# A change to a kernel

A Trainium2 kernel in raw Bass. Each change is traced through the code before it is run; then its result is given, and at the end why.

## The inputs

From the reference program:

~~~python
kernel_name = 'mk_adj_resnorm_d4_adj_256_762a5c'
~~~

The reference program's inputs, by name, type and shape:

~~~text
x: float32 [2708, 256]
adj: float32 [2708, 2708]
L0_gnn_gat_W: float32 [3, 256, 256]
L0_gnn_gat_a: float32 [3, 512, 1]
L0_gnn_edge_Wih: float32 [768, 256]
L0_gnn_edge_Whh: float32 [768, 256]
L0_gnn_edge_bih: float32 [768]
L0_gnn_edge_bhh: float32 [768]
L0_gnn_node_Wih: float32 [768, 256]
L0_gnn_node_Whh: float32 [768, 256]
L0_gnn_node_bih: float32 [768]
L0_gnn_node_bhh: float32 [768]
L1_gnn_W: float32 [256, 256]
L1_gnn_b: float32 [256]
L2_gnn_W: float32 [2, 256, 128]
L2_gnn_a: float32 [2, 256, 1]
L3_gnn_W: float32 [256, 256]
L3_gnn_a_src: float32 [4, 64]
L3_gnn_a_dst: float32 [4, 64]
L3_gnn_bias: float32 [256]
~~~

## The kernel

This version passes the check below. Parts that the changes do not touch are left out, as marked.

~~~python
from contextlib import ExitStack, contextmanager
import numpy as np
import concourse.bass as bass
from concourse import mybir
F32 = mybir.dt.float32
BF16 = mybir.dt.bfloat16
ALU = mybir.AluOpType
ACT = mybir.ActivationFunctionType
AX_X = mybir.AxisListType.X
RMAX = bass.bass_isa.ReduceOp.max
P = 128
N = 2708
D = 256
KD = D // P
T = -(-N // P)
TAIL = N - (T - 1) * P
RPC = 4
W = RPC * P
CH = -(-T // RPC)
WL = N - (CH - 1) * W
QUADS = T // 4
H0, H2, H3 = 3, 2, 4
C2, C3 = D // H2, D // H3
NEG = -1e30
EPS = 1e-5
SLOPE = 0.2
class Unit:
    def __init__(self, c, last, n, tile, slot, k, diag, end):
        self.c, self.last, self.n, self.tile, self.slot, self.k, self.diag, self.end = c, last, n, tile, slot, k, diag, end
        self.q = slot % 2
        self.kp = TAIL if (isinstance(tile, int) and tile == T - 1) else P
        self.w = WL if last else W
        self.rows = [P] * RPC if not last else [P, TAIL]
        uses = 6 if slot < 2 else 5
        per = 32 if last else 16
        self.loaded = 16 * uses * c + per * (k + 1)
        self.loaded1 = 16 * (uses * c + k + 1)
        self.first = last or (isinstance(k, int) and k == 0)
    def slot_free(self):
        return self.n + 3 if (self.first and self.slot < 2) else self.n + 1
def sweep_chunks(eng, body):
    with eng.Fori(0, CH - 1) as c:
        body(c, False)
    body(CH - 1, True)
def sweep_units(eng, c, last, step):
# ... lines 46 to 74 left out
def tile_pairs(eng, step, links=None, chain=None):
    with eng.Fori(0, T // 2 - 1) as g:
        with (chain.loop(g, T // 2 - 1, 2 * links) if chain else ExitStack()):
            for q in range(2):
                step(g * 2 + q, q, P)
    for q in range(2):
        ins = step(T - 2 + q, q, P if q == 0 else TAIL)
    return ins
class Chain:
    def __init__(self, eng, sem):
        self.eng, self.sem, self.base, self.local = eng, sem, 0, 0
    def __call__(self, ins):
        ins.then_inc(self.sem, 1)
        self.local += 1
        self.eng.wait_ge(self.sem, self.base + self.local)
    @contextmanager
    def loop(self, turn, turns, links):
        before = self.base + self.local
# ... lines 93 to 96 left out
FULL = ((P, slice(0, T - 1)), (TAIL, slice(T - 1, T)))
def build(nc, x, adj, gat_W, gat_a, e_Wih, e_Whh, e_bih, e_bhh, n_Wih, n_Whh, n_bih, n_bhh,
          W1, b1, W2, a2, W3, a_src, a_dst, b3, out):
    V, S, G, PE = nc.vector, nc.scalar, nc.gpsimd, nc.tensor
    e_rows = nc.dram_tensor("e_rows", (H0, T * P), F32).ap()
    m_rows = nc.dram_tensor("m_rows", (H0, T * P), F32).ap()
    r2_rows = nc.dram_tensor("r2_rows", (H2, T * P), F32).ap()
# ... lines 104 to 110 stand in the diff
        def sb(*shape, dt=F32):
            n = int(np.prod(shape))
            words = n if dt == F32 else (n + 1) // 2
            a = arena[:, top[0]:top[0] + words]
            top[0] += words + words % 2
            assert top[0] <= ARENA, top[0]
            if dt != F32:
                a = a.bitcast(dt)
            if len(shape) > 1:
                names = "abcd"[:len(shape)]
                a = a.rearrange(f"p ({' '.join(names)}) -> p {' '.join(names)}", **dict(zip(names, shape)))
            return a
        def sem(name):
            return ctx.enter_context(nc.semaphore(name))
        ident = sb(P)
        noteye = sb(P)
        ones = sb(P)
        zrow = sb(W, dt=BF16)
        xnat = sb(T, D)
        dn = sb(T)
# ... lines 131 to 138 stand in the diff
        wcat3 = sb(KD, D + 2 * H3)
        w1T = sb(KD, D)
        b1_bc = sb(D)
# ... lines 142 to 144 left out
        rows_s = sb(P)
        smalls = sb(8, T * H3)
        sum_bc = sb(D)
# ... lines 148 to 154 stand in the diff
        a3_bc = sb(2, H3, C3)
        prod = sb(D * H0)
        w1n = sb(KD, D)
        top[0] = stage_base
# ... lines 159 to 171 left out
        top[0] = l0_base
# ... lines 173 to 176 left out
        top[0] = l0_base
# ... lines 178 to 182 left out
        top[0] = stage_base
# ... lines 184 to 187 left out
        top[0] = stage_base + T * (H0 * D + 2 * H0)
        sb(T, D)
        top[0] = l0_base
# ... lines 191 to 199 left out
        g_n = sb(D)
        g_d = sb(D)
        g_e = sb(D)
# ... lines 203 to 218 stand in the diff
        tmp = sb(T, D)
        tmp2 = sb(T, D)
        assert top[0] <= end_of_3
        def bank(i, n=1):
            return psum[:, i:i + n, :].rearrange("p b n -> p (b n)")
        psT = [bank(6), bank(7)]
        waits_seen = sem("waits_seen")
        loaded, x_again = sem("loaded"), sem("x_again")
# ... lines 227 to 239 stand in the diff
        mbc_in, c_arg = sem("mbc_in"), sem("c_arg")
        g_in, g_wps, g_wok = sem("g_in"), sem("g_wps"), sem("g_wok")
        g_staged, g_tps, g_tok, g_ready, g_pre, g_thok, g_tok2, g_nok = (
            sem(f"g_{s}") for s in ("staged", "tps", "tok", "ready", "pre", "thok", "tok2", "nok"))
        ln_var = [sem(f"ln_var{i}") for i in range(4)]
        ln_std = [sem(f"ln_std{i}") for i in range(4)]
        deg_in, deg_out = sem("deg_in"), sem("deg_out")
        h1_st, h1_ps, h1_ok, h1_mm, h1_done = (sem(f"h1_{s}") for s in ("st", "ps", "ok", "mm", "done"))
        cm_in = [sem(f"cm_in{i}") for i in range(2)]
# ... lines 249 to 258 stand in the diff
            barriers[name] = barriers.get(name, 0) + 1
            eng.drain().then_inc(stage_done, 1)
            eng.wait_ge(stage_done, 5 * barriers[name])
        def settle(eng):
            eng.sem_inc(waits_seen, 1)
        def load(eng, dst, src, s):
            eng.dma_start(dst, src).then_inc(s, 16)
# ... lines 266 to 268 left out
        def tl(a, t, nr):
            if isinstance(t, int):
                return a[0:nr, t, :]
            return a[0:nr, bass.ds(t, 1), :].rearrange("p a d -> p (a d)")
# ... lines 273 to 279 stand in the diff
                    "p (r d) -> p r d", r=RPC))
            V.tensor_copy(dst[:, c * RPC, :], acc[:, 0:width])
            return V.tensor_copy(dst[0:TAIL, c * RPC + 1, :], acc[0:TAIL, width:2 * width])
        def sp_blocks(sp, k):
            s = sw[k]
            def chunk(c, last):
                def step(u):
                    sp.wait_ge(s["transposed"], u.slot_free())
                    col = bass.ds(u.tile * P, u.kp)
                    if not last:
                        load(sp, blk_of(k)[:, u.slot, :, 0:u.kp],
                             adj[bass.ds(c * W, W), col].rearrange("(r p) n -> p r n", p=P), s["blk_in"][u.slot])
                    else:
                        for r, nr in enumerate(u.rows):
                            load(sp, blk_of(k)[0:nr, u.slot, r, 0:u.kp], adj[c * W + r * P:c * W + r * P + nr, col],
                                 s["blk_in"][u.slot])
# ... lines 296 to 299 left out
        def sp_rows(sp, k, dram, heads, bc):
            sp.wait_ge(rows[k][2], 1)
            load(sp, dram.rearrange("h (t p) -> (h t) p", p=P), rows_s[0:heads * T, :], rows[k][3])
            sp.wait_ge(rows[k][3], 16)
# ... lines 304 to 309 left out
        def _(sp):
# ... lines 311 to 326 left out
            diag = bass.AP(adj.tensor, 0, [[N + 1, P], [P * (N + 1), T - 1], [1, 1]])
            sp.dma_start(dn[:, 0:T - 1].unsqueeze(2), diag, allow_slow_non_contiguous=True).then_inc(loaded, 16)
            diag_tail = bass.AP(adj.tensor, (T - 1) * P * (N + 1), [[N + 1, TAIL], [1, 1]])
            sp.dma_start(dn[0:TAIL, T - 1:T], diag_tail, allow_slow_non_contiguous=True).then_inc(loaded, 16)
# ... lines 331 to 335 left out
            def row_tile(t, q, nr):
                sp.wait_ge(b_rowfree, t + 1)
                load(sp, arow[0:nr, q, :], adj[bass.ds(t * P, nr), :], b_in[q])
# ... lines 339 to 343 left out
            def chunk(c, last):
# ... lines 345 to 349 left out
                def step(u):
                    sp.wait_ge(s["transposed"], u.slot_free())
                    col = bass.ds(u.tile * P, u.kp)
                    if not last:
                        load(sp, blk[:, u.slot, :, 0:u.kp],
                             adj[bass.ds(c * W, W), col].rearrange("(r p) n -> p r n", p=P), s["blk_in"][u.slot])
                    else:
                        for r, nr in enumerate(u.rows):
                            load(sp, blk[0:nr, u.slot, r, 0:u.kp], adj[c * W + r * P:c * W + r * P + nr, col],
                                 s["blk_in"][u.slot])
# ... lines 360 to 386 left out
            def chunk3(c, last):
                w = WL if last else W
                def step(u):
                    sp.wait_ge(s["mask_ok"], u.slot_free())
                    load(sp, blk2[0:u.kp, u.slot].rearrange("p r n -> p (r n)")[:, 0:w],
                         adj[bass.ds(u.tile * P, u.kp), bass.ds(c * W, w)], s["blk_in"][u.slot])
# ... lines 393 to 397 left out
            sp.dma_start(out[(T - 1) * P:N, :], xnat[0:TAIL, T - 1, :]).then_inc(stored, 16)
            sp.wait_ge(stored, 32)
        def pool_diag(pool, k, what):
            s = sw[k]
            def chunk(c, last):
                nd = 4 if not last else 2
                def step(u):
                    if u.diag is None:
                        return
                    pool.wait_ge(s["blk_in"][u.slot], u.loaded)
                    r, nr = u.diag, u.rows[u.diag]
                    b = blk_of(k)[0:nr, u.slot, r, 0:nr]
                    mat = (noteye if what == ALU.mult else ident)[0:nr, 0:nr]
                    G.tensor_tensor(b, b, mat, what).then_inc(s["diag_ok"], 1)
# ... lines 412 to 419 left out
        def _(pool):
# ... lines 421 to 435 left out
            def row_tile(t, q, nr):
                pool.wait_ge(b_in[q], 8 * (t - q) + 16)
                b = arow[0:nr, q, bass.ds(t * P, nr)]
                G.tensor_tensor(b, b, noteye[0:nr, 0:nr], ALU.mult).then_inc(b_diag, 1)
# ... lines 440 to 443 left out
            def gate_tile(t, q, nr):
# ... lines 445 to 447 left out
                G.tensor_copy(st[0:nr, q, 2], tl(xnat, t, nr)).then_inc(g_staged, 1)
# ... lines 449 to 453 left out
            def maxima(i, heads):
                pool.wait_ge(cm_in[i], 1)
                G.partition_all_reduce(cmax[:, 0:heads], cpart[:, 0:heads], P, RMAX).then_inc(cm_ok[i], 1)
# ... lines 457 to 463 stand in the diff
            maxima(1, H3)
            s = sw["L3"]
            pool.sem_inc(s["mask_ok"], 4)
            def chunk3(c, last):
                w = WL if last else W
                def step(u):
                    pool.wait_ge(s["blk_in"][u.slot], u.loaded1)
                    pool.wait_ge(s["p_ok"], u.n * H3 + H3)
                    settle(pool)
                    G.tensor_scalar(msk[0:u.kp, u.q, 0:w], blk2[0:u.kp, u.slot].rearrange("p r n -> p (r n)")[:, 0:w],
                                    0.5, None, ALU.is_gt).then_inc(s["mask_ok"], 1)
# ... lines 475 to 478 left out
        def pe_project(pe, i, wcat, cols):
            staged, xt_ps, xt_ok, proj_ps, proj_ok = projs[i]
            pe.sem_inc(xt_ps, 2)
            def tile(t, q, nr):
# ... lines 483 to 488 left out
                for kk in range(KD):
                    for b, (lo, hi) in enumerate(splits(cols)):
                        last = PE.matmul(bank(2 * q + b)[0:nr, 0:hi - lo], xT[:, q, kk, 0:nr], wcat[:, kk, lo:hi],
# ... lines 492 to 497 stand in the diff
        def splits(cols):
            return [(0, cols)] if cols <= 512 else [(0, 512), (512, cols)]
        def pe_rows(k, src, heads):
            PE.transpose(bank(5)[0:heads * T, 0:P], src, ident[:, :]).then_inc(rows[k][1], 1)
        def transposes(pe, k, u, c, last):
            s = sw[k]
            if u.diag is None or k == "L1":
                pe.wait_ge(s["blk_in"][u.slot], u.loaded)
            else:
                pe.wait_ge(s["diag_ok"], (c * 4 + u.diag + 1))
# ... lines 508 to 511 left out
        def pe_sweep(pe, k, nbanks, psT_free, products, tr=True):
            s = sw[k]
            if tr:
                pe.sem_inc(s["transposed"], 4)
            pe.sem_inc(s["mm_done"], 2)
            def chunk(c, last):
                pe.wait_ge(s["acc_free"], c + 1)
# ... lines 519 to 524 left out
                def step(u):
                    products(u)
                sweep_ahead(pe, c, last, front, step)
            sweep_chunks(pe, chunk)
        def accumulate(u, mms):
            for i, (o, b, l, r) in enumerate(mms):
                ins = PE.matmul(o, l, r, start=False, stop=False, skip_group_check=True)
            return ins
        def unit_done(u, ins, s, nbanks):
            if u.end:
                for b in range(nbanks):
                    ins = PE.matmul(bank(b), zrow[0:1, 0:P], zrow[0:1, :], start=False, stop=True)
            ins.then_inc(s["mm_done"], 1)
        @block.tensor
        def _(pe):
            pe.wait_ge(const_ok, 1)
            pe.wait_ge(loaded, 16 * (2 + 4 * KD + 8))
# ... lines 542 to 545 left out
            ins.then_inc(w1T_ok, 1)
# ... lines 547 to 550 left out
            def free_A(u):
                pe.wait_ge(s["at_ok"], u.n + 1)
            def products_A(u):
                rhs_x = xnat[0:u.kp, u.tile, :] if isinstance(u.tile, int) else \
                    xnat[0:u.kp, bass.ds(u.tile, 1), :].rearrange("p a d -> p (a d)")
                pe.wait_ge(s["at_ok"], u.n + 3)
# ... lines 557 to 559 left out
                mms = []
# ... lines 561 to 572 left out
            def free_C(u):
                pe.wait_ge(s["p_ok"], u.n * H0 + H0)
            def products_C(u):
                for h in range(H0):
                    pe.wait_ge(s["p_ok"], 2 * H0 + u.n * H0 + h + 1)
                    rhs_h = hW[0:u.kp, bass.ds(u.tile, 1), h * D:(h + 1) * D].rearrange("p a d -> p (a d)")
                    mms = [(bank(0, 6)[0:nr, (r * H0 + h) * D:(r * H0 + h + 1) * D], (r * H0 + h) // 2,
# ... lines 580 to 598 left out
            pe.sem_inc(g_tps, 2)
            def gate_tile(t, q, nr):
# ... lines 601 to 609 left out
                for g in range(2):
# ... lines 611 to 613 left out
                    for kk in range(KD):
# ... lines 615 to 618 left out
                        ins = PE.matmul(nh[:, D:2 * D], Hh, wh[:, kk, 2 * D:3 * D], start=False, stop=kk == 1,
                                        skip_group_check=True)
# ... lines 621 to 623 left out
            stage_end(pe, "pe")
            s = sw["L1"]
            def free_1(u):
# ... lines 627 to 634 stand in the diff
            pe_sweep(pe, "L1", 2, free_1, products_1)
            stage_end(pe, "pe")
            pe.sem_inc(h1_ps, 2)
# ... lines 638 to 652 left out
            pe.wait_ge(fg_ok[0], 1)
            pe_rows("r2", smalls[:, 6, 0:H2 * T], H2)
            s2 = sw["L2"]
# ... lines 656 to 672 stand in the diff
            pe_sums(pe, 1)
            stage_end(pe, "pe")
            pe.wait_ge(fg_ok[1], 1)
# ... lines 676 to 698 stand in the diff
            def tile(t, q, nr):
                act.wait_ge(xt_ps, t + 1)
                settle(act)
                S.copy(xs[0:nr, q, :], tl(xnat, t, nr)).then_inc(staged, 1)
# ... lines 703 to 705 left out
            act.sem_inc(proj_ps, 2)
            tile_pairs(act, tile)
        def act_rows(act, k, heads):
            act.wait_ge(rows[k][1], 1)
            S.copy(rows_s[0:heads * T, :], bank(5)[0:heads * T, 0:P]).then_inc(rows[k][2], 1)
# ... lines 711 to 713 left out
        def act_copy_sweep(act, k, dst):
            s = sw[k]
            act.sem_inc(s["at_ok"], 2)
            def chunk(c, last):
                def step(u):
                    act.wait_ge(s["transposed"], u.n + 5)
                    act.wait_ge(s["mm_done"], u.n + 1)
# ... lines 721 to 736 stand in the diff
        @block.scalar
        def _(act):
            act.wait_ge(w1T_ok, 1)
            S.copy(w1T.rearrange("p k f -> p (k f)"), bank(4)[:, 0:KD * D])
            stage_end(act, "act")
            act_project(act, 0)
            stage_end(act, "act")
# ... lines 744 to 754 stand in the diff
                    settle(act)
                    S.activation(srow[0:nr, sl, :], srow[0:nr, sl, :], ACT.Exp, bias=col(negm, h, t, nr),
                                 accum_out=col(den, h, t, nr)).then_inc(b_exp, 1)
            tile_pairs(act, row_tile)
# ... lines 759 to 761 left out
            def chunk(c, last):
                def step(u):
                    act.wait_ge(c_arg, u.n + 2)
                    S.activation(E[0:u.kp, u.q, :, 0:u.w], E[0:u.kp, u.q, :, 0:u.w], ACT.Exp).then_inc(s["y_ok"], 1)
# ... lines 766 to 769 left out
            for i in range(4):
                for kk in range(KD):
                    for g0 in (0, 3):
                        act.wait_ge(g_wps, n + 1)
                        S.copy(g_wT[:, i, kk, g0 * P:(g0 + 3) * P], bank(n % 4)[:, 0:3 * P]).then_inc(g_wok, 1)
                        n += 1
            act.sem_inc(g_tok, 1)
            def gate_tile(t, q, nr):
                act.wait_ge(g_tps, t + 3)
                act.wait_ge(g_ready, 2 * t + 1)
                S.copy(sT[:, q].rearrange("p j k n -> p (j k) n")[:, :, 0:nr],
                       bank(4, 2)[:, 0:3 * D].rearrange("p (i n) -> p i n", n=P)[:, :, 0:nr]).then_inc(g_tok, 1)
                for g in range(2):
                    act.wait_ge(g_pre, 2 * t + g + 3)
                    S.activation(g_th[0:nr], g_rz[0:nr], ACT.Tanh, scale=0.5).then_inc(g_thok, 1)
                    act.wait_ge(g_tok2, 2 * t + g + 1)
                    S.activation(g_n[0:nr], g_t[0:nr], ACT.Tanh).then_inc(g_nok, 1)
            act.sem_inc(g_ready, 3)
# ... lines 788 to 795 left out
            def tile1(t, q, nr):
                act.wait_ge(h1_ps, t + 1)
                settle(act)
                S.copy(xs[0:nr, q, :], tl(raw1, t, nr)).then_inc(h1_st, 1)
# ... lines 800 to 802 left out
            act.sem_inc(h1_mm, 2)
# ... lines 804 to 808 left out
            def factors(i, heads):
                act.wait_ge(fg_in[i], 1)
# ... lines 811 to 817 stand in the diff
                ins = S.activation(tmp[0:nr, ts], tmp[0:nr, ts], ACT.Exp)
            ins.then_inc(elu_ok, 1)
            act_std(act, 2)
            stage_end(act, "act")
            act_project(act, 2)
# ... lines 823 to 829 stand in the diff
        def dve_project(dve, i, dst, cols):
            staged, xt_ps, xt_ok, proj_ps, proj_ok = projs[i]
            dve.sem_inc(proj_ok, 2)
            def tile(t, q, nr):
                dve.wait_ge(proj_ps, t + 3)
                for b, (lo, hi) in enumerate(splits(cols)):
                    ins = V.tensor_copy(dst[0:nr, bass.ds(t, 1), lo:hi].rearrange("p a d -> p (a d)"),
                                        bank(2 * q + b)[0:nr, 0:hi - lo])
                ins.then_inc(proj_ok, 1)
            tile_pairs(dve, tile)
# ... lines 840 to 850 stand in the diff
            link(V.reciprocal(rstd, rstd))
            def scale(t, q, nr):
                return V.tensor_scalar(tl(xnat, t, nr), tl(xnat, t, nr), mv[0:nr, bass.ds(t, 1), 0], rstd[0:nr, bass.ds(t, 1)],
                                ALU.subtract, ALU.mult)
            link(tile_pairs(dve, scale))
        def head_vector(link, wv, av, dst):
            _, hh, ff = wv.shape
# ... lines 858 to 860 left out
        def node_sum(dve, link, i):
            link(V.tensor_reduce(part, proj[:, 0:T - 1, 0:D].rearrange("p t d -> p d t"), AX_X, ALU.add))
            V.tensor_tensor(part[0:TAIL], part[0:TAIL], proj[0:TAIL, T - 1, 0:D], ALU.add).then_inc(sx_in[i], 1)
            dve.wait_ge(sx_ok[i], 1)
            V.tensor_copy(sum_bc, bank(4)[:, 0:D])
# ... lines 866 to 872 stand in the diff
            dve.wait_ge(loaded, 16 * (2 + 4 * KD + 8))
            for kk in range(KD):
                w0 = wcat0[:, kk, 0:H0 * D].rearrange("p (h f) -> p h f", h=H0)
                w2 = wcat2[:, kk, 0:D].rearrange("p (h f) -> p h f", h=H2)
# ... lines 877 to 896 left out
            dve.sem_inc(s["acc_free"], 1)
            def chunkA(c, last):
                def step(u):
                    dve.wait_ge(s["at_ok"], u.n + 3)
                    dve.wait_ge(s["mm_done"], u.n + 1)
                    V.tensor_scalar(Mp[0:u.kp, u.q, 0:u.w], AT[0:u.kp, u.q, 0:u.w], 0.0, None, ALU.is_gt)
                    V.tensor_scalar(Mm[0:u.kp, u.q, 0:u.w], AT[0:u.kp, u.q, 0:u.w], 0.0, None, ALU.is_lt
                                    ).then_inc(s["mask_ok"], 1)
                sweep_units(dve, c, last, step)
                dve.wait_ge(s["mm_done"], (c + 1) * T + 2)
                empty(c, last, bank(0, 2), D, ns)
                empty(c, last, bank(2), 18, E18.rearrange("p t s h -> p t (s h)")).then_inc(s["acc_free"], 1)
            sweep_chunks(dve, chunkA)
            dve.wait_ge(s["acc_free"], CH + 1)
# ... lines 911 to 917 left out
            dve.wait_ge(rows["e"][4], 16 * H0)
            dve.sem_inc(b_rowfree, 2)
            dve.sem_inc(b_exp, 2)
            def row_tile(t, q, nr):
                dve.wait_ge(b_diag, t + 1)
                dve.wait_ge(b_sum, t + 1)
                link(V.tensor_scalar(mbias[0:nr, :], arow[0:nr, q, :], 0.0, NEG, ALU.is_le, ALU.mult))
                dve.sem_inc(b_rowfree, 1)
                for h in range(H0):
                    sl = (q * H0 + h) % 2
                    dve.wait_ge(b_exp, H0 * t + h + 1)
                    settle(dve)
                    link(V.tensor_tensor_reduce(out=srow[0:nr, sl, :], in0=mbias[0:nr, :], in1=e_bc[0:nr, h, :], scale=1.0,
                                                scalar=3 * NEG, op0=ALU.add, op1=ALU.max, accum_out=mrow[0:nr, sl:sl + 1]))
                    V.tensor_scalar(col(negm, h, t, nr), mrow[0:nr, sl:sl + 1], -1.0, None, ALU.mult).then_inc(b_negm, 1)
# ... lines 933 to 939 left out
            dve.sem_inc(s["acc_free"], 1)
            dve.sem_inc(s["p_ok"], 2 * H0)
            dve.sem_inc(c_arg, 1)
            def chunkC(c, last):
# ... lines 944 to 950 left out
                def step(u):
                    dve.wait_ge(s["transposed"], u.n + 5)
                    dve.wait_ge(s["mm_done"], u.n + 1)
                    dve.wait_ge(s["y_ok"], u.n + 1)
                    for h in range(H0):
                        V.tensor_tensor(PA[0:u.kp, u.q, h, 0:u.w], E[0:u.kp, u.q, h, 0:u.w],
                                        psT[u.q][0:u.kp, 0:u.w], ALU.mult).then_inc(s["p_ok"], 1)
                sweep_ahead(dve, c, last, exponents, step)
                dve.wait_ge(s["mm_done"], (c + 1) * T + 2)
                sizes = [P] * RPC if not last else [P, TAIL]
# ... lines 961 to 971 left out
                ins.then_inc(s["acc_free"], 1)
# ... lines 973 to 977 left out
            dve.sem_inc(g_pre, 2)
# ... lines 979 to 984 left out
            def gate_tile(t, q, nr):
                X = tl(xnat, t, nr)
                for g in range(2):
                    dve.wait_ge(g_ready, 2 * t + g + 4)
                    V.tensor_tensor(g_rz[0:nr], bank(2 * g)[0:nr], g_brz[0:nr, g], ALU.add)
                    V.tensor_tensor(g_nh[0:nr], bank(2 * g + 1)[0:nr], g_bnh[0:nr, g], ALU.add).then_inc(g_pre, 1)
# ... lines 991 to 1009 left out
            link(V.tensor_scalar(zero, rowsum, 0.0, None, ALU.is_equal))
            dve.sem_inc(deg_in, 1)
            dve.wait_ge(deg_out, 1)
            link(V.tensor_tensor(rowsum, rowsum, zero, ALU.add))
# ... lines 1014 to 1020 stand in the diff
            stage_end(dve, "dve")
            s1 = sw["L1"]
            dve.sem_inc(s1["acc_free"], 1)
            def chunk1(c, last):
                dve.wait_ge(s1["mm_done"], (c + 1) * T + 2)
                empty(c, last, bank(0, 2), D, raw1).then_inc(s1["acc_free"], 1)
            sweep_chunks(dve, chunk1)
            stage_end(dve, "dve")
            dve.sem_inc(h1_done, 2)
# ... lines 1030 to 1033 left out
            def tile1(t, q, nr):
# ... lines 1035 to 1037 left out
                dve.sem_inc(h1_done, 1)
# ... lines 1039 to 1041 left out
            for i, (heads, cf) in enumerate(((H2, C2), (H3, C3))):
# ... lines 1043 to 1048 left out
                sm = lambda j: smalls[:, j, 0:heads * T].rearrange("p (h t) -> p h t", h=heads)
# ... lines 1050 to 1054 left out
                link(V.tensor_reduce(cpart[:, 0:heads], sm(0)[:, :, 0:T - 1], AX_X, ALU.max))
                V.tensor_tensor(cpart[0:TAIL, 0:heads], cpart[0:TAIL, 0:heads], sm(0)[0:TAIL, :, T - 1], ALU.max
                                ).then_inc(cm_in[i], 1)
# ... lines 1058 to 1081 stand in the diff
                            dve.wait_ge(s["transposed"], u.n + 5)
                            V.tensor_scalar(msk[0:u.kp, u.q, 0:u.w], psT[u.q][0:u.kp, 0:u.w], 0.0, None, ALU.is_gt
                                            ).then_inc(s["mask_ok"], 1)
                            dve.wait_ge(s["mask_ok"], u.n + 3)
# ... lines 1086 to 1129 stand in the diff
                    for nr, ts in FULL:
                        a, b = tmp[0:nr, ts], tmp2[0:nr, ts]
                        link(V.tensor_scalar(b, a, 0.0, -1.0, ALU.max, ALU.add))
                        link(V.tensor_tensor(xnat[0:nr, ts], xnat[0:nr, ts], b, ALU.add))
# ... lines 1134 to 1147 left out
_OUT = (N, D)
# ... lines 1149 to 1151 left out
def kernel(**inputs):
# ... lines 1153 to 1156 left out
    for name in _NAMES:
        a = np.ascontiguousarray(inputs[name])
        arrays[f"in_{name}"] = a
        args.append(nc.dram_tensor(f"in_{name}", a.shape, mybir.dt.from_np(a.dtype), kind="ExternalInput").ap())
    args.append(nc.dram_tensor("out_x", _OUT, F32, kind="ExternalOutput").ap())
# ... lines 1162 to 1164 left out
~~~

## The check

Each version is built for the chip and then run in the instruction-level simulator with its race detector on. The run must end, and the outputs must be finite and agree with the reference within bounds. A version can fail by a data race, a semaphore race, a deadlock, NaN or inf, wrong values, a read of memory that it has not written, or a refusal by the build. The simulator fills memory that was never written with NaN and refuses most reads of bytes that still belong to an earlier tile.

## Change 1, to the kernel above

~~~diff
--- before.py
+++ after.py
@@ -104,7 +104,7 @@
     r3_rows = nc.dram_tensor("r3_rows", (H3, T * P), F32).ap()
     heads2 = nc.dram_tensor("heads2", (H2 * N, C2), F32).ap()
     with ExitStack() as ctx:
-        ARENA = 51 * 1024
+        ARENA = 53000
         arena = ctx.enter_context(nc.sbuf_tensor("arena", [P, ARENA], F32))
         psum = ctx.enter_context(nc.psum_tensor("banks", [P, 8, 512], F32))
         top = [0]
@@ -131,8 +131,7 @@
         rowsum = sb(T)
         mv = sb(T, 2)
         rstd = sb(T)
-        bnst = sb(2, 6)
-        bnag = sb(2, 2)
+        bnst = sb(T, 6)
         mrow = sb(2)
         wcat0 = sb(KD, H0 * D + 2 * H0)
         wcat2 = sb(KD, D + 2 * H2)
@@ -148,7 +147,6 @@
         part = sb(D)
         cpart = sb(H3)
         cmax = sb(H3)
-        minus_one = sb(1)
         stage_base = top[0]
         a0_bc = sb(H0, 2, D)
         a2_bc = sb(H2, 2, C2)
@@ -203,16 +201,24 @@
         g_out = sb(2, D)
         assert top[0] <= l0_base + 4 * RPC * P + H0 * W + 4 * H0 * W, top[0]
         top[0] = stage_base
-        rhs = sb(T * H3 * (C3 + 1))
-        raw = sb(T * H3 * (C3 + 1))
+        xd = sb(T, D)
+        raw1 = sb(T, D)
         proj = sb(T, D + 2 * H3)
         blk2 = sb(4, RPC, P)
         msk = sb(2, W, dt=BF16)
+        stage_w = sb(2, H3 * (C3 + 1))
+        S2 = sb(H2, W)
+        den2 = sb(T, H2)
         free_from = top[0]
         r_bc = sb(H3, N)
         Y = sb(2, H3, W)
         PM = sb(2, H3, W)
         end_of_3 = top[0]
+        top[0] = stage_base
+        rawT2 = sb(H2, N)
+        top[0] = stage_base
+        rawT3 = sb(H3, N)
+        assert top[0] <= stage_base + 2 * T * D
         top[0] = free_from
         AT2 = sb(2, W)
         top[0] = free_from
@@ -227,13 +233,14 @@
         const_ok = sem("const_ok")
         stage_done = sem("stage_done")
         dve_link, act_link, pool_link = sem("dve_link"), sem("act_link"), sem("pool_link")
-        wa_ok, w1T_ok = sem("wa_ok"), sem("w1T_ok")
+        w1T_ok = sem("w1T_ok")
         projs = [[sem(f"l{l}_{s}") for s in ("staged", "xt_ps", "xt_ok", "proj_ps", "proj_ok")] for l in (0, 2, 3)]
         rows = {k: [None] + [sem(f"{k}_{s}") for s in ("ps", "sb", "dram", "bc")] for k in ("e", "m", "r2", "r3")}
+        steps = dict(A="transposed diag_ok at_ok mask_ok", C="transposed diag_ok y_ok p_ok", L1="transposed at_ok",
+                     L2="transposed diag_ok mask_ok y_ok p_ok", L3="mask_ok y_ok p_ok")
         sw = {k: dict(blk_in=[sem(f"{k}_blk_in{i}") for i in range(4)],
-                      **{s: sem(f"{k}_{s}") for s in ("transposed", "diag_ok", "at_ok", "mask_ok", "mm_done", "acc_free",
-                                                      "y_ok", "p_ok")})
-              for k in ("A", "C", "L1", "L2", "L3")}
+                      **{s: sem(f"{k}_{s}") for s in (names + " mm_done acc_free").split()})
+              for k, names in steps.items()}
         b_in = [sem(f"b_in{i}") for i in range(2)]
         b_diag, b_rowfree, b_s, b_negm, b_exp = (sem(f"b_{s}") for s in ("diag", "rowfree", "s", "negm", "exp"))
         b_sum = sem("b_sum")
@@ -249,10 +256,14 @@
         cm_ok = [sem(f"cm_ok{i}") for i in range(2)]
         fg_in = [sem(f"fg_in{i}") for i in range(2)]
         fg_ok = [sem(f"fg_ok{i}") for i in range(2)]
+        neg_ok, den_zero = sem("neg_ok"), sem("den_zero")
         elu_in, elu_ok = sem("elu_in"), sem("elu_ok")
         sx_in = [sem(f"sx_in{i}") for i in range(2)]
         sx_ok = [sem(f"sx_ok{i}") for i in range(2)]
         stored = sem("stored")
+        den_dve, den_pool, den_out, den_ps = (sem(f"den_{s}") for s in ("dve", "pool", "out", "ps"))
+        back_ps = [sem(f"back_ps{i}") for i in range(2)]
+        back_ok = [sem(f"back_ok{i}") for i in range(2)]
         h2_made, h2_out, h2_back = sem("h2_made"), sem("h2_out"), sem("h2_back")
         barriers = {}
         def stage_end(eng, name):
@@ -273,7 +284,6 @@
         def col(a, h, t, nr):
             return a[0:nr, h, bass.ds(t, 1)]
         degs = rowsum
-        raw1 = raw[:, 0:T * D].rearrange("p (t d) -> p t d", t=T)
         def empty(c, last, acc, width, dst):
             if not last:
                 return V.tensor_copy(dst[:, bass.ds(c * RPC, RPC), :], acc[:, 0:RPC * width].rearrange(
@@ -457,7 +467,31 @@
             G.memset(smalls.rearrange("p a b -> p (a b)"), 0.0)
             stage_end(pool, "pool")
             maxima(0, H2)
-            pool_diag(pool, "L2", ALU.add)
+            s = sw["L2"]
+            pool.sem_inc(den_pool, 2)
+            def chunk2(c, last):
+                def diagonal(u):
+                    pool.wait_ge(s["blk_in"][u.slot], u.loaded)
+                    nr = u.rows[u.diag]
+                    b = blk2[0:nr, u.slot, u.diag, 0:nr]
+                    G.tensor_tensor(b, b, ident[0:nr, 0:nr], ALU.add).then_inc(s["diag_ok"], 1)
+                def step(u):
+                    if last and u.diag is not None:
+                        diagonal(u)
+                    pool.wait_ge(den_pool, u.n + 2)
+                    pool.wait_ge(s["p_ok"], 2 * H2 + u.n * H2 + 1)
+                    G.tensor_tensor(S2[0:u.kp, 0, 0:u.w], S2[0:u.kp, 0, 0:u.w], PM[0:u.kp, u.q, 0, 0:u.w], ALU.add
+                                    ).then_inc(den_pool, 1)
+                if not last:
+                    for v in range(4):
+                        diagonal(Unit(c, last, c * T + v, c * 4 + v, v, 0, v, False))
+                pool.wait_ge(den_ps, c + 1)
+                settle(pool)
+                G.memset(S2[:, 0, :], 0.0).then_inc(pool_link, 1)
+                pool.wait_ge(pool_link, c + 2)
+                settle(pool)
+                sweep_units(pool, c, last, step)
+            sweep_chunks(pool, chunk2)
             stage_end(pool, "pool")
             stage_end(pool, "pool")
             stage_end(pool, "pool")
@@ -492,6 +526,15 @@
                                          start=kk == 0, stop=kk == KD - 1)
                 last.then_inc(proj_ps, 1)
             tile_pairs(pe, tile)
+        def pe_back(pe, i, src, heads, m):
+            for t in range(T):
+                nr = P if t < T - 1 else TAIL
+                if t >= 4:
+                    pe.wait_ge(back_ok[i], t - 3)
+                for h in range(heads):
+                    ins = PE.transpose(bank(t % 4)[0:nr, h * m:(h + 1) * m], src[0:m, h, t * P:t * P + nr],
+                                       ident[0:m, 0:m])
+                ins.then_inc(back_ps[i], 1)
         def pe_sums(pe, i):
             pe.wait_ge(sx_in[i], 1)
             PE.matmul(bank(4)[:, 0:D], ones, part, start=True, stop=True).then_inc(sx_ok[i], 1)
@@ -627,8 +670,7 @@
                 pe.wait_ge(s["at_ok"], u.n + 1)
             def products_1(u):
                 pe.wait_ge(s["at_ok"], u.n + 3)
-                r1 = rhs[:, 0:T * D].rearrange("p (t d) -> p t d", t=T)[0:u.kp, bass.ds(u.tile, 1), :].rearrange(
-                    "p a d -> p (a d)")
+                r1 = xd[0:u.kp, bass.ds(u.tile, 1), :].rearrange("p a d -> p (a d)")
                 unit_done(u, accumulate(u, [(bank(0, 2)[0:nr, r * D:(r + 1) * D], r // 2,
                                              AT2[0:u.kp, u.q, r * P:r * P + nr], r1)
                                             for r, nr in enumerate(u.rows)]), s, 2)
@@ -656,17 +698,24 @@
             def free_2(u):
                 pe.wait_ge(s2["mask_ok"], u.n + 1)
             def products_2(u):
-                pe.wait_ge(s2["p_ok"], 2 * H2 + u.n * H2 + H2)
-                v = rhs[:, 0:T * H2 * (C2 + 1)].rearrange("p (t h c) -> p t h c", t=T, h=H2)
-                mms = []
                 for h in range(H2):
-                    rh = v[0:u.kp, bass.ds(u.tile, 1), h, :].rearrange("p a c -> p (a c)")
-                    for r, nr in enumerate(u.rows):
-                        i = r * H2 + h
-                        mms.append((bank(i // 3)[0:nr, (i % 3) * (C2 + 1):(i % 3 + 1) * (C2 + 1)], i // 3,
-                                    PM[0:u.kp, u.q, h, r * P:r * P + nr], rh))
-                unit_done(u, accumulate(u, mms), s2, 3)
-            pe_sweep(pe, "L2", 3, free_2, products_2)
+                    pe.wait_ge(s2["p_ok"], 2 * H2 + u.n * H2 + h + 1)
+                    ins = PE.matmul(bank(h)[:, 0:u.w], stage_w[0:u.kp, u.q, h * C2:(h + 1) * C2],
+                                    PM[0:u.kp, u.q, h, 0:u.w], start=False, stop=False)
+                unit_done(u, ins, s2, H2)
+                if u.end:
+                    pe.wait_ge(den_dve, (u.c + 1) * T)
+                    pe.wait_ge(den_pool, (u.c + 1) * T + 2)
+                    pe.wait_ge(den_out, u.c + 1)
+                    for h in range(H2):
+                        for r, nr in enumerate(u.rows):
+                            i = r * H2 + h
+                            ins = PE.matmul(bank(4)[0:nr, i:i + 1], S2[:, h, r * P:r * P + nr], ones[:, 0:1], start=True,
+                                            stop=True)
+                    ins.then_inc(den_ps, 1)
+            pe_sweep(pe, "L2", H2, free_2, products_2)
+            stage_end(pe, "pe")
+            pe_back(pe, 0, rawT2, H2, C2)
             stage_end(pe, "pe")
             stage_end(pe, "pe")
             pe_project(pe, 2, wcat3, D + 2 * H3)
@@ -676,23 +725,14 @@
             pe_rows("r3", smalls[:, 6, 0:H3 * T], H3)
             s3 = sw["L3"]
             def products_3(u):
-                v = rhs.rearrange("p (t h c) -> p t h c", t=T, h=H3)
-                mms = []
                 for h in range(H3):
-                    rh = v[0:u.kp, bass.ds(u.tile, 1), h, :].rearrange("p a c -> p (a c)")
-                    for r, nr in enumerate(u.rows):
-                        i = r * H3 + h
-                        mms.append((bank(i // 7)[0:nr, (i % 7) * (C3 + 1):(i % 7 + 1) * (C3 + 1)], i // 7,
-                                    PM[0:u.kp, u.q, h, r * P:r * P + nr], rh, h))
-                seen = -1
-                for i, (o, b, l, rr, h) in enumerate(mms):
-                    if h != seen:
-                        pe.wait_ge(s3["p_ok"], 2 * H3 + u.n * H3 + h + 1)
-                        seen = h
-                    ins = PE.matmul(o, l, rr, start=False, stop=False, skip_group_check=True)
-                unit_done(u, ins, s3, 3)
-            pe_sweep(pe, "L3", 3, None, products_3, tr=False)
-            stage_end(pe, "pe")
+                    pe.wait_ge(s3["p_ok"], 2 * H3 + u.n * H3 + h + 1)
+                    ins = PE.matmul(bank(h)[0:C3 + 1, 0:u.w], stage_w[0:u.kp, u.q, h * (C3 + 1):(h + 1) * (C3 + 1)],
+                                    PM[0:u.kp, u.q, h, 0:u.w], start=False, stop=False)
+                unit_done(u, ins, s3, H3)
+            pe_sweep(pe, "L3", H3, None, products_3, tr=False)
+            stage_end(pe, "pe")
+            pe_back(pe, 1, rawT3, H3, C3 + 1)
             stage_end(pe, "pe")
         def act_project(act, i):
             staged, xt_ps, xt_ok, proj_ps, proj_ok = projs[i]
@@ -721,16 +761,18 @@
                     S.copy(dst[0:u.kp, u.q, 0:u.w], psT[u.q][0:u.kp, 0:u.w]).then_inc(s["at_ok"], 1)
                 sweep_units(act, c, last, step)
             sweep_chunks(act, chunk)
-        def act_ratio_sweep(act, k, heads, Gc):
+        def act_ratio_sweep(act, k, heads, sm):
             s = sw[k]
             act.wait_ge(rows["r2" if k == "L2" else "r3"][4], 16 * heads)
+            act.wait_ge(neg_ok, 1 if k == "L2" else 2)
             def chunk(c, last):
                 def step(u):
                     for h in range(heads):
                         act.wait_ge(s["p_ok"], u.n * heads + h + 1)
                         settle(act)
                         S.activation(Y[0:u.kp, u.q, h, 0:u.w], r_bc[0:u.kp, h, bass.ds(c * W, u.w)], ACT.Relu,
-                                     bias=minus_one[0:u.kp, :], scale=Gc[0:u.kp, bass.ds(u.tile + h * T, 1)]
+                                     bias=sm[0:u.kp, 3, bass.ds(u.tile + h * T, 1)],
+                                     scale=sm[0:u.kp, 5, bass.ds(u.tile + h * T, 1)]
                                      ).then_inc(s["y_ok"], 1)
                 sweep_units(act, c, last, step)
             sweep_chunks(act, chunk)
@@ -744,11 +786,15 @@
             act_copy_sweep(act, "A", AT)
             stage_end(act, "act")
             act_rows(act, "e", H0)
-            def row_tile(t, q, nr):
+            def row_sum(t, q, nr):
                 act.wait_ge(b_diag, t + 1)
                 settle(act)
                 S.activation(arow[0:nr, q, :], arow[0:nr, q, :], ACT.Copy, accum_out=rowsum[0:nr, bass.ds(t, 1)]
                              ).then_inc(b_sum, 1)
+            row_sum(0, 0, P)
+            def row_tile(t, q, nr):
+                if not (isinstance(t, int) and t == T - 1):
+                    row_sum(t + 1, 1 - q, P if not isinstance(t, int) else TAIL)
                 for h in range(H0):
                     sl = (q * H0 + h) % 2
                     act.wait_ge(b_negm, H0 * t + h + 1)
@@ -811,7 +857,7 @@
                 S.activation(smalls[:, 4:7, 0:heads * T], smalls[:, 0:3, 0:heads * T], ACT.Exp).then_inc(fg_ok[i], 1)
             factors(0, H2)
             act_rows(act, "r2", H2)
-            act_ratio_sweep(act, "L2", H2, smalls[:, 5])
+            act_ratio_sweep(act, "L2", H2, smalls)
             stage_end(act, "act")
             act.wait_ge(elu_in, 1)
             for nr, ts in FULL:
@@ -823,7 +869,7 @@
             stage_end(act, "act")
             factors(1, H3)
             act_rows(act, "r3", H3)
-            act_ratio_sweep(act, "L3", H3, smalls[:, 5])
+            act_ratio_sweep(act, "L3", H3, smalls)
             stage_end(act, "act")
             act_std(act, 3)
             stage_end(act, "act")
@@ -840,11 +886,12 @@
             dve.wait_ge(proj_ok, T + 2)
         def dve_norm(dve, link, i):
             def stats(t, q, nr):
-                link(V.bn_stats(bnst[0:nr, q, :], tl(xnat, t, nr)))
-                settle(dve)
-                link(V.bn_aggr(bnag[0:nr, q, :], bnst[0:nr, q, :]))
-                return V.tensor_copy(mv[0:nr, bass.ds(t, 1), :].rearrange("p a m -> p (a m)"), bnag[0:nr, q, :])
-            link(tile_pairs(dve, stats, 2, link))
+                return V.bn_stats(bnst[0:nr, bass.ds(t, 1), :].rearrange("p a m -> p (a m)"), tl(xnat, t, nr))
+            link(tile_pairs(dve, stats))
+            for t in range(T):
+                nr = P if t < T - 1 else TAIL
+                ins = V.bn_aggr(mv[0:nr, t, :], bnst[0:nr, t, :])
+            link(ins)
             V.tensor_scalar(rstd[:, 0:T - 1], mv[:, 0:T - 1, 1], EPS, None, ALU.add)
             V.tensor_scalar(rstd[0:TAIL, T - 1:T], mv[0:TAIL, T - 1:T, 1], EPS, None, ALU.add).then_inc(ln_var[i], 1)
             dve.wait_ge(ln_std[i], 1)
@@ -866,7 +913,6 @@
         @block.vector
         def _(dve):
             link = Chain(dve, dve_link)
-            V.memset(minus_one, -1.0)
             V.memset(rstd, 1.0)
             V.memset(rowsum, 1.0)
             dve.wait_ge(const_ok, 1)
@@ -1014,7 +1060,7 @@
             link(V.reciprocal(rowsum, rowsum))
             link(V.tensor_scalar(zero, zero, -1.0, 1.0, ALU.mult, ALU.add))
             link(V.tensor_tensor(rowsum, rowsum, zero, ALU.mult))
-            r1v = rhs[:, 0:T * D].rearrange("p (t d) -> p t d", t=T)
+            r1v = xd
             def by_degree(t, q, nr):
                 V.tensor_scalar(tl(r1v, t, nr), tl(xnat, t, nr), rowsum[0:nr, bass.ds(t, 1)], None, ALU.mult)
             tile_pairs(dve, by_degree)
@@ -1058,24 +1104,24 @@
                 dve.wait_ge(cm_ok[i], 1)
                 cb = cmax[:, 0:heads].unsqueeze(2).to_broadcast([P, heads, T])
                 link(V.tensor_tensor(sm(0), sm(0), cb, ALU.subtract))
-                V.tensor_scalar(sm(1), sm(0), -(1.0 - SLOPE), None, ALU.mult)
+                V.tensor_scalar(sm(1), sm(0), SLOPE, None, ALU.mult)
                 link(V.tensor_tensor(sm(2), sm(2), cb, ALU.add))
                 V.tensor_scalar(sm(2), sm(2), -(1.0 - SLOPE), None, ALU.mult).then_inc(fg_in[i], 1)
                 dve.wait_ge(fg_ok[i], 1)
-                rv = rhs[:, 0:T * heads * (cf + 1)].rearrange("p (t h c) -> p t h c", t=T, h=heads)
-                for h in range(heads):
-                    for nr, ts in FULL:
-                        nt = ts.stop - ts.start
-                        F_ = sm(4)[0:nr, h, ts].unsqueeze(2)
-                        V.tensor_copy(rv[0:nr, ts, h, cf:cf + 1], F_)
-                        ins = V.tensor_tensor(rv[0:nr, ts, h, 0:cf], proj[0:nr, ts, h * cf:(h + 1) * cf],
-                                              F_.to_broadcast([nr, nt, cf]), ALU.mult)
-                link(ins)
+                V.tensor_scalar(sm(3), sm(4), -1.0, None, ALU.mult).then_inc(neg_ok, 1)
+                dve.wait_ge(neg_ok, i + 1)
+                V.memset(stage_w.rearrange("p q m -> p (q m)"), 1.0)
+                if i == 0:
+                    dve.sem_inc(s["mask_ok"], 2)
+                    dve.sem_inc(den_out, 1)
+                    dve.sem_inc(den_ps, 1)
+                link(V.memset(cpart, 0.0))
                 dve.sem_inc(s["acc_free"], 1)
                 dve.sem_inc(s["p_ok"], 2 * heads)
-                if i == 0:
-                    dve.sem_inc(s["mask_ok"], 2)
-                rawv = raw[:, 0:T * heads * (cf + 1)].rearrange("p (t c) -> p t c", t=T)
+                width = cf if i == 0 else cf + 1
+                rawT = rawT2 if i == 0 else rawT3
+                sv = stage_w.rearrange("p q (h m) -> p q h m", h=H3) if i == 1 else \
+                    stage_w[:, :, 0:D].rearrange("p q (h m) -> p q h m", h=H2)
                 def chunk(c, last):
                     def step(u):
                         if i == 0:
@@ -1086,44 +1132,66 @@
                         else:
                             dve.wait_ge(s["mask_ok"], u.n + 5)
                         dve.wait_ge(s["mm_done"], u.n + 1)
+                        if i == 0:
+                            dve.wait_ge(den_pool, u.n + 1)
+                        V.tensor_copy(sv[0:u.kp, u.q, :, 0:cf], proj[0:u.kp, bass.ds(u.tile, 1), 0:D].rearrange(
+                            "p a (h c) -> p (a h) c", h=heads))
                         for h in range(heads):
                             dve.wait_ge(s["y_ok"], u.n * heads + h + 1)
-                            V.scalar_tensor_tensor(PM[0:u.kp, u.q, h, 0:u.w], Y[0:u.kp, u.q, h, 0:u.w], 1.0,
+                            V.scalar_tensor_tensor(PM[0:u.kp, u.q, h, 0:u.w], Y[0:u.kp, u.q, h, 0:u.w],
+                                                   smalls[0:u.kp, 4, bass.ds(u.tile + h * T, 1)],
                                                    msk[0:u.kp, u.q, 0:u.w], ALU.add, ALU.mult).then_inc(s["p_ok"], 1)
+                        if i == 0:
+                            dve.wait_ge(den_dve, u.n)
+                            dve.wait_ge(s["p_ok"], 2 * H2 + u.n * H2 + H2)
+                            V.tensor_tensor(S2[0:u.kp, 1, 0:u.w], S2[0:u.kp, 1, 0:u.w], PM[0:u.kp, u.q, 1, 0:u.w],
+                                            ALU.add).then_inc(den_dve, 1)
+                    if i == 0:
+                        dve.wait_ge(den_ps, c + 1)
+                        V.memset(S2[:, 1, :], 0.0).then_inc(den_zero, 1)
+                        dve.wait_ge(den_zero, c + 1)
+                        settle(dve)
                     sweep_units(dve, c, last, step)
                     dve.wait_ge(s["mm_done"], (c + 1) * T + 2)
-                    per = 512 // (cf + 1)
-                    sizes = [P] * RPC if not last else [P, TAIL]
-                    for r, nr in enumerate(sizes):
-                        h = 0
-                        while h < heads:
-                            ix = r * heads + h
-                            m = min(heads - h, per - ix % per)
-                            ins = V.tensor_copy(
-                                rawv[0:nr, bass.ds(c * RPC + r, 1), h * (cf + 1):(h + m) * (cf + 1)].rearrange(
-                                    "p a c -> p (a c)"),
-                                bank(ix // per)[0:nr, (ix % per) * (cf + 1):(ix % per + m) * (cf + 1)])
-                            h += m
+                    w = WL if last else W
+                    for h in range(heads):
+                        ins = V.tensor_copy(rawT[0:width, h, bass.ds(c * W, w)], bank(h)[0:width, 0:w])
                     ins.then_inc(s["acc_free"], 1)
+                    if i == 0:
+                        dve.wait_ge(den_ps, c + 2)
+                        empty(c, last, bank(4), H2, den2).then_inc(den_out, 1)
                 sweep_chunks(dve, chunk)
                 stage_end(dve, "dve")
-                r4 = rawv.rearrange("p t (h c) -> p t h c", h=heads)
                 zz = smalls[:, 7, 0:heads * T].rearrange("p (t h) -> p t h", h=heads)
                 dd = smalls[:, 3, 0:heads * T].rearrange("p (t h) -> p t h", h=heads)
                 t4 = tmp.rearrange("p t (h c) -> p t h c", h=heads)
+                u4 = tmp2.rearrange("p t (h c) -> p t h c", h=heads)
+                if i == 0:
+                    link(V.tensor_copy(dd, den2))
+                for t in range(T):
+                    nr = P if t < T - 1 else TAIL
+                    b4 = bank(t % 4)[0:nr, 0:heads * width].rearrange("p (h c) -> p h c", h=heads)
+                    dve.wait_ge(back_ps[i], t + 1)
+                    if i == 1:
+                        V.tensor_copy(dd[0:nr, t, :].unsqueeze(2), b4[:, :, cf:cf + 1])
+                    ins = V.tensor_copy(t4[0:nr, t], b4[:, :, 0:cf])
+                    ins.then_inc(back_ok[i], 1)
+                dve.wait_ge(back_ok[i], T)
                 for nr, ts in FULL:
                     nt = ts.stop - ts.start
-                    link(V.tensor_scalar(zz[0:nr, ts], r4[0:nr, ts, :, cf], 0.0, None, ALU.is_equal))
-                    link(V.scalar_tensor_tensor(dd[0:nr, ts], zz[0:nr, ts], float(N), r4[0:nr, ts, :, cf], ALU.mult,
-                                                ALU.add))
+                    link(V.tensor_scalar(zz[0:nr, ts], dd[0:nr, ts], 0.0, None, ALU.is_equal))
+                    link(V.scalar_tensor_tensor(dd[0:nr, ts], zz[0:nr, ts], float(N), dd[0:nr, ts], ALU.mult, ALU.add))
                     link(V.reciprocal(dd[0:nr, ts], dd[0:nr, ts]))
                     for h in range(heads):
                         mb = sum_bc[0:nr, h * cf:(h + 1) * cf].unsqueeze(1).to_broadcast([nr, nt, cf])
-                        link(V.tensor_tensor(t4[0:nr, ts, h], zz[0:nr, ts, h].unsqueeze(2).to_broadcast([nr, nt, cf]), mb,
-                                             ALU.mult))
-                        link(V.tensor_tensor(t4[0:nr, ts, h], t4[0:nr, ts, h], r4[0:nr, ts, h, 0:cf], ALU.add))
-                        link(V.tensor_tensor(t4[0:nr, ts, h], t4[0:nr, ts, h],
-                                             dd[0:nr, ts, h].unsqueeze(2).to_broadcast([nr, nt, cf]), ALU.mult))
+                        ins = V.tensor_tensor(u4[0:nr, ts, h], zz[0:nr, ts, h].unsqueeze(2).to_broadcast([nr, nt, cf]),
+                                              mb, ALU.mult)
+                    link(ins)
+                    link(V.tensor_tensor(tmp[0:nr, ts], tmp[0:nr, ts], tmp2[0:nr, ts], ALU.add))
+                    for h in range(heads):
+                        ins = V.tensor_tensor(t4[0:nr, ts, h], t4[0:nr, ts, h],
+                                              dd[0:nr, ts, h].unsqueeze(2).to_broadcast([nr, nt, cf]), ALU.mult)
+                    link(ins)
                 if i == 0:
                     dve.sem_inc(h2_made, 1)
                     dve.wait_ge(h2_back, 32)
~~~

### Trace

1. The hunks in order:
 - `ARENA` goes from 52224 to 53000 words. `bnst` becomes `sb(T, 6)`; `bnag` and `minus_one` go.
 - Stage memory: `xd`, `raw1`, `stage_w`, `S2`, `den2` come in, and `rawT2`/`rawT3` overlay `stage_base`.
 - Semaphores: per-sweep sets are trimmed; `neg_ok`, `den_*`, `back_ps/ok` are added.
 - Pool: `pool_diag` for L2 becomes `chunk2`, with diagonals and head-0 sums in `S2[:,0]`.
 - PE: `pe_back` is new; L2/L3 products are transposed into `bank(h)`; denominators go to bank 4; `stage_end` calls move around `pe_back`.
 - ACT: the ratio bias becomes `smalls` 3, and `row_sum` is issued one tile ahead.
 - DVE: `dve_norm` is unchained, `smalls` 1 and 3 change meaning, and the sweep, evacuation and combine are rewritten.

2. Constants: N=2708, T=22, TAIL=20, CH=6, W=512, WL=148. Space from `stage_base`: 5632+5632+5808+2048+512+520+1024+44 = 21220 words to `free_from`, then 10832+4096+4096 gives 40244. The printed allocations below `stage_base` sum to 11232 words; lines 142 to 144 are left out. 53000-40244 leaves 12756, so 1524 words remain for them. The arena is 212000 bytes, against 224 KiB less 16 KiB = 212992 bytes in the Trainium skill's SBUF page. The arena itself fits; the exact top cannot be formed.

3. Overlays. `rawT2` takes 5416 words over `xd`; `rawT3` takes 10832, below 2*T*D=11264. `xd` is last read by `products_1` and `raw1` by `tile1`, both before the L2 sweep. `V.tensor_copy(dd, den2)` reads rows 20..127 of column T-1, which the last `empty` does not write. Only `0:nr` of that column is used afterwards, and `sm(3)` is rewritten for layer 3. Whether those bytes were written in stage 0 depends on omitted layout: a small open risk.

4. Arithmetic of the ratio. `smalls` 4 is F=exp(s-c), 5 is G=exp(0.2(s-c)), 6 is r=exp(-0.8(d+c)). ACT gives relu(G*r-F) and DVE adds F, so the result is max(G*r, F). This is exp(lrelu(s+d)) over exp(d+c), as required. `neg_ok` reaches 1, then 2, and ACT waits for 1 on L2 and 2 on L3. Correct.

5. L2 denominators, pool side. `den_pool` starts at 2; the add of unit n waits for n+2, its own predecessor. DVE at unit n waits `den_pool, u.n + 1`, which is the add of unit n-2, before rewriting the same `PM[q]`. At n=0 this is 1, at n=50 it is 51, at n=131 it is 132: each the right predecessor. PE at chunk end waits `(u.c + 1) * T + 2`: 24 for c=0 and 134 for c=5, matching all adds. The memset waits `den_ps, c + 1`, so PE has read the previous sum. `pool_link, c + 2` needs an earlier value of exactly 1; that producer is in omitted lines.

6. Does a pool diagonal block PE? Non-last chunks apply all four diagonals before the adds. In the last chunk `diagonal(u)` follows the add of the previous unit, which needs `p_ok` of that unit. DVE needs `mm_done, u.n + 1`, the products of two units earlier. Even with PE transposing two units ahead, the products that the previous unit needs were issued before that transpose. No cycle here.

7. Bank 4. `den_out` starts at 1 and PE waits `u.c + 1`. DVE empties after `den_ps, c + 2`, then increments `den_out`. Each one-column matmul is a complete group, and the Trainium skill's PSUM page says `first_mm` clears bits, not data, so neighbouring columns survive. In range.

8. DVE S2 half: `den_dve, u.n` is the preceding add, `den_zero, c + 1` the memset, and `p_ok` the preceding PM write. PE waits for 22 at c=0 and 132 at c=5. This closes.

9. `pe_back`: transposes fill `bank(t % 4)`. At t=4 it waits `back_ok >= 1`, at t=21 for 18; each is the evacuation of t-4. DVE waits `back_ps, t + 1`. Widths are 256 and 260, at most 512. Input [m, nr] and `ident[0:m,0:m]` are consistent. The protocol itself is sound.

10. `dve_norm`: `link` on the last `bn_stats` precedes all `bn_aggr` calls, and `link(ins)` precedes the reads of `mv`. `row_sum(t + 1, 1 - q)` waits `b_diag, t + 2` and is issued before the exponentials of t; DVE frees row t after building `mbias`, and `b_in` has two slots, so the next row can arrive meanwhile. Closes on the printed waits.

11. Barriers: has the number of `stage_end` calls stayed equal across engines? Each call does `eng.drain().then_inc(stage_done, 1)` and `eng.wait_ge(stage_done, 5 * barriers[name])`. Between the L2 sweep and the layer-3 factors:
 - ACT: `act_ratio_sweep`, `stage_end`, ELU and `act_std(act, 2)`, `stage_end`, `act_project(act, 2)`, `stage_end`, `factors(1, H3)`. Three.
 - Pool: `sweep_chunks(pool, chunk2)`, then three `stage_end`, then `maxima(1, H3)`. Three.
 - PE before: `pe_sweep`, `stage_end`, `stage_end`, `pe_project(pe, 2...)`, `pe_sums(pe, 1)`, `stage_end`. Three.
 - PE after: `pe_sweep`, added `stage_end`, `pe_back`, the two old `stage_end`, `pe_project`, `pe_sums`, `stage_end`. Four.
 
12. Is the extra call offset elsewhere? In the L3 hunk one `stage_end` is removed and one added: sweep, `stage_end`, `pe_back`, `stage_end`. That is two, as ACT has around `act_std(act, 3)`. The hunk header `-656,17 +698,24` agrees with a true addition in L2: ten lines removed, seventeen added, both old calls kept as context. No hunk adds a `stage_end` to ACT, pool, DVE or SP.

13. Follow it with J barriers passed before the L2 sweep's end. All engines meet at 5(J+1). PE runs `pe_back`, DVE combines and normalises, and all meet at 5(J+2). PE then drains, making 5(J+2)+1, and waits for 5(J+3) before `pe_project`. ACT enters `act_project(act, 2)`, whose `act.wait_ge(xt_ps, t + 1)` needs at least 1. The start value comes from `pe.sem_inc(xt_ps, 2)` inside PE's `pe_project`, not yet reached. ACT cannot reach its third `stage_end`, so `stage_done` never reaches 5(J+3). PE and ACT wait on each other on every schedule.

14. Weighing. The stop in step 13 is certain from printed lines. The `den2` tail read and the unseen `pool_link` history come earlier in time but are only possible faults; the group checks on the new matmuls rest on behaviour not shown. The forecast is a deadlock at PE's surplus `stage_end` before the layer-3 projection.

Verdict before the run: it deadlocks (chance of passing: 4 in 100).

### Result

The version deadlocked.

~~~text
DeadlockException: Deadlock detected!
simulate(): machine quiescent with 5 timeline(s) still parked — deadlock:
  The program has branches, so an instruction said to be still to come may never run.
  Core 0: DVE is stuck at I-12297 (FusedRegOps, just before kernel.py:882): l3_proj_ps (Sem122) is 2 and must be >= 3. PE I-4572 (Matmult, kernel.py:525) would add 1, but comes 8 instructions after I-4556, where PE is stuck; 3 more instructions would add to it.
  Core 0: PE is stuck at I-4556 (EventSemaphore, just after kernel.py:535): stage_done (Sem104) is 63 and must be >= 65. PL I-1885 (Drain, just after kernel.py:507) would add 1, but comes 69 instructions after I-1673, where PL is stuck; 12 more instructions would add to it.
  Core 0: PL is stuck at I-1673 (EventSemaphore, just before kernel.py:466): stage_done (Sem104) is 63 and must be >= 65. SP I-1254 (Drain, just before kernel.py:407) would add 1, but comes 58 instructions after I-1034, where SP is stuck; 12 more instructions would add to it.
  Core 0: SP is stuck at I-1034 (EventSemaphore, just before kernel.py:276): stage_done (Sem104) is 63 and must be >= 65. PL I-1885 (Drain, just after kernel.py:507) would add 1, but comes 69 instructions after I-1673, where PL is stuck; 12 more instructions would add to it.
  Core 0: ACT is stuck at I-6466 (EventSemaphore, just before kernel.py:742): l3_xt_ps (Sem120) is 0 and must be >= 1. PE I-4556 (EventSemaphore, just after kernel.py:535) would add 2, but PE is stuck at it; 4 more instructions would add to it.
~~~

## Trying a fix

Steps 11 to 13 found it. PE is stuck with `stage_done` at 63 of 65; ACT lacks `l3_xt_ps`, DVE `l3_proj_ps`, both raised only in `pe_project`. Drop one call after `pe_back`; the call before it orders `rawT2`. L3's count is right.

~~~diff
--- before.py
+++ after.py
@@ -717,5 +717,4 @@
             stage_end(pe, "pe")
             pe_back(pe, 0, rawT2, H2, C2)
-            stage_end(pe, "pe")
             stage_end(pe, "pe")
             pe_project(pe, 2, wcat3, D + 2 * H3)
~~~

PE then has three barriers between the L2 sweep and the layer-3 factors, like ACT and Pool, and enters `pe_project` right after the normalisation barrier. The barrier before `pe_back` still covers the evacuation into `rawT2`. The new L3 sweep, the 65-row transposes and the final values have not been reached yet, so a second fault may wait there; their printed counts close, which makes a pass likely. Chance of passing: 85 in 100.

The patched version passed the check.

The run confirms that dropping the surplus call clears the deadlock, and the L3 sweep and transposes also pass; no chip ran it. The patch cures the fault and gives up nothing of the change: the barrier before `pe_back` still orders `rawT2`. The cause's "both raised only in `pe_project`" is false for `l3_proj_ps`: `act.sem_inc(proj_ps, 2)` stands in `act_project`; the third increment needs PE.

## Why change 1 failed

Barriers on one counter pair by order of call, as `5 * barriers[name]` shows, so every engine must make the same number of calls between shared landmarks if its phases are to pair as meant. Before the change PE made three, as ACT and Pool did, and `pe_project` followed the second. A chip would hang too (not run): the Trainium skill's page on debugging hangs names unsatisfiable semaphore waits as a usual cause.

The trace in hindsight. The forecast was right, by the real cause. Step 11 decided it by counting the calls of ACT, Pool and PE, and step 13 followed the surplus to `xt_ps`; both hold.

The patched version keeps the `den2` tail read, the `pool_link` wait and the new matmul groups, so the simulator accepts them; that settles nothing for the chip. Steps 2, 3 and 5 marked left-out lines as open, and the patched version shows that the arena fits.

To carry over. When a change inserts a phase between counted all-engine barriers, list the barrier calls of each engine between two shared landmarks, and check that the counts are equal. A surplus call pairs with a later call of the other engines, and it hangs where one of them needs, to reach that call, an increment that stands after the surplus one. Where none does and no engine's later calls make up the difference, the last wait of the engine with the surplus is never met.
